# A change to a kernel

A Trainium2 kernel in raw Bass. Each change is traced through the code before it is run; then its result is given, and at the end why.

## The inputs

From the reference program:

~~~python
kernel_name = 'mk_early_fusion_embed_d2_tok_img1024_r4_9e9d65'
~~~

The reference program's inputs, by name, type and shape:

~~~text
x: float32 [32, 3, 128, 128]
x_txt: int32 [32, 128]
L0_tok_W: float32 [768, 256]
L0_tok_b: float32 [256]
L0_txt_weight: float32 [50257, 256]
L0_attn_wq: float32 [256, 256]
L0_attn_wk: float32 [256, 256]
L0_attn_wv: float32 [256, 256]
L0_ffn_w_up: float32 [1024, 256]
L0_ffn_w_down: float32 [256, 1024]
L1_attn_omega: float32 [1, 1, 512]
L1_attn_Win: float32 [1024, 256]
L1_attn_Wl: float32 [512, 512]
L1_attn_bl: float32 [512]
L1_attn_Wv: float32 [512, 512]
L1_attn_bv: float32 [512]
L1_attn_Wout: float32 [256, 512]
L1_ffn_router_indices: int32 [512, 2]
L1_ffn_routing_weights: float32 [512, 8]
L1_ffn_gate_up_proj: float32 [8, 256, 512]
L1_ffn_gate_up_proj_bias: float32 [8, 512]
L1_ffn_down_proj: float32 [8, 256, 256]
L1_ffn_down_proj_bias: float32 [8, 256]
~~~

## The kernel

This version passes the check below. Parts that the changes do not touch are left out, as marked.

~~~python
from contextlib import ExitStack
import concourse.bass as bass
from concourse import mybir
ALU = mybir.AluOpType
ACT = mybir.ActivationFunctionType
F32 = mybir.dt.float32
F32R = mybir.dt.float32r
I32 = mybir.dt.int32
U32 = mybir.dt.uint32
AX_X = mybir.AxisListType.X
P = 128
NB = 32
D = 256
DC = D // P
N_IMG = 64
N_TXT = 128
T = N_IMG + N_TXT
KP = 3 * 16 * 16
KPC = KP // P
FF = 1024
FC = FF // P
G = NB // 2
TILES = 3
GT = TILES * P
DI = 512
# ... lines 26 to 31 left out
MT = 512
LIMIT = 7.0
ALPHA = 1.702
def wait(eng, sem, count):
    if isinstance(count, int) and count <= 0:
        return
    eng.wait_ge(sem, count)
def settle(eng):
    eng.nop(nofuse=True)
# ... lines 41 to 43 left out
def part_a(nc, W, io, consts):
    with ExitStack() as ctx:
# ... lines 46 to 49 left out
        stage = sb("weight_stage", [P, 4 * DI])
        absum, abparts = sb("abs_sum", [P, 4]), sb("abs_sum_parts", [P, 32])
        half_alpha = sb("half_alpha", [P, 2])
        bias_tok = sb("patch_bias", [P, D])
        ids = sb("text_ids", [P, 2, 2], I32)
        tok_h, tok_l = sb("tokW_hi", [P, KPC, D], F32R), sb("tokW_lo", [P, KPC, D], F32R)
        qk_h, qk_l = sb("qk_hi", [P, DC, D], F32R), sb("qk_lo", [P, DC, D], F32R)
# ... lines 57 to 60 left out
        patches = sb("patches", [P, KPC, P])
        pat_h, pat_l = sb("patches_hi", [P, KPC, P], F32R), sb("patches_lo", [P, KPC, P], F32R)
        emb = sb("embedded", [P, 2, TILES, D])
# ... lines 64 to 67 left out
        tT_h, tT_l = sb("tT_hi", [P, DC, GT], F32R), sb("tT_lo", [P, DC, GT], F32R)
# ... lines 69 to 76 left out
        den2, scale2 = sb("ln2_den", [P, TILES]), sb("ln2_scale", [P, TILES])
        xn2 = sb("x2_normed", [P, TILES, D])
        x2_h, x2_l = sb("x2T_hi", [P, DC, GT], F32R), sb("x2T_lo", [P, DC, GT], F32R)
        act = sb("gelu_out", [P, DEEP, GT])
        sq = sb("gelu_sq", [P, DEEP, GT])
        warm, warm_gelu = sb("exp_table_warm", [P, 1]), sb("gelu_table_warm", [P, 1])
# ... lines 83 to 85 left out
        wq, wk = (flat_act[:, i * DC * D:(i + 1) * DC * D].rearrange("p (a b) -> p a b", a=DC) for i in range(2))
        tern_tmp = sq[:].rearrange("p a b -> p (a b)")[:, 0:1024]
        vec, soft = sb("channel_vectors", [P, 3, IC]), sb("softplus", [P, 7, IC])
        ms, rms = sb("rms_mean", [P, TILES]), sb("rms_root", [P, TILES])
        rden, rscale = sb("rms_den", [P, TILES]), sb("rms_scale", [P, TILES])
        ps = ctx.enter_context(nc.psum_tensor("psA", [P, 8, 512], F32))
# ... lines 92 to 100 stand in the diff
                pT_lo pv_done rinv_done h1_done ln2_stats ln2_aggr ln2_pair ln2_roots ln2_den ln2_scale ln2_out
                x2T_done x2_hi x2_lo up_done gelu_done sq_done ffn_hi ffn_lo ffn_lo_v sqsum_done ss_done ms_done rms_done
                warmed gelu_warmed rden_done rscale_done down_done h2_done stored
                vec_in c1 c2 c3 c4 c5 c6 c7 c8 rows_out raw_in""".split():
# ... lines 105 to 107 left out
        chunks = []
        for src, hi, lo in ((io["tokW"], tok_h, tok_l), (io["wvT"], wv_h, wv_l)):
            cols = flat(hi).shape[1]
            for a in range(0, cols, 1024):
                b = min(cols, a + 1024)
# ... lines 113 to 126 stand in the diff
                if prepare is not None and isinstance(g, int):
                    prepare(g)
                for kind, k in order:
                    off = offset.get(kind, 1)
                    if not isinstance(g, int) or 0 <= g + off < G:
                        piece(kind, k, g + off, (sl + off) % 2, half + (sl + off) // 2)
            for g in (-4, -3, -2, -1, 0, 1):
                step(g, g % 2, g // 2)
            with eng.Fori(1, G // 2 - 2) as half_:
                step(2 * half_, 0, half_)
# ... lines 137 to 144 stand in the diff
        lo_pool = [k for k in range(FC) if k not in lo_vector]
        def wait_lo(eng, n, k):
            if k < 0:
                n, k = n - 1, k + FC
            if isinstance(n, int) and n < 0:
                return
            if k in lo_vector:
                eng.wait_ge(s["ffn_lo_v"], len(lo_vector) * n + lo_vector.index(k) + 1)
            else:
                eng.wait_ge(s["ffn_lo"], len(lo_pool) * n + lo_pool.index(k) + 1)
# ... lines 155 to 192 stand in the diff
                    sp.wait_ge(s["h2_done"], TILES * (n + 1))
                    for j in range(2):
                        sp.dma_start(io["h2"][2 * n + j, 0:N_IMG, :],
                                     h[j * N_IMG:(j + 1) * N_IMG, sl, 0, :]).then_inc(s["stored"], 16)
                        sp.dma_start(io["h2"][2 * n + j, N_IMG:T, :], h[:, sl, 1 + j, :]).then_inc(s["stored"], 16)
            run(sp, piece, prepare)
            sp.wait_ge(s["rows_out"], 16)
            sp.wait_ge(s["raw_in"], 64)
            sp.wait_ge(s["stored"], 64 * G)
        @block.gpsimd
        def _(pool):
            nc.gpsimd.memset(mask[:], 0.0).then_inc(s["mask_zero"], 1)
            pool.wait_ge(s["mask_zero"], 1)
            nc.gpsimd.affine_select(out=mask[:, 0, :], in_=mask[:, 0, :], compare_op=ALU.is_ge, fill=MASKED,
                                    base=0, pattern=[[-1, D]], channel_multiplier=1).then_inc(s["mask_zero"], 1)
            pool.wait_ge(s["mask_zero"], 2)
            nc.gpsimd.affine_select(out=mask[:, 0, 0:N_IMG], in_=mask[:, 0, 0:N_IMG], compare_op=ALU.is_ge,
                                    fill=MASKED, base=N_IMG - 1, pattern=[[0, N_IMG]],
                                    channel_multiplier=-1).then_inc(s["mask_zero"], 1)
            nc.gpsimd.memset(mask[:, 1, N_IMG:2 * N_IMG], MASKED)
            nc.gpsimd.memset(mask[:, 2, 0:N_IMG], MASKED)
# ... lines 214 to 229 stand in the diff
                                            ALU.subtract).then_inc(s["ffn_lo"], 1)
                if kind == "patch_split":
                    pool.wait_ge(s["patch_hi"], n + 1)
                    nc.gpsimd.tensor_tensor(pat_l[:], patches[:], pat_h[:].bitcast(F32),
                                            ALU.subtract).then_inc(s["patch_lo"], 1)
                if kind == "root1":
                    pool.wait_ge(s["ln_aggr"], n + 1)
                    settle(pool)
                    nc.gpsimd.tensor_scalar(ve[:], moments[:, :, 1], LN_EPS, None, ALU.add).then_inc(s["ln_ve"], 1)
# ... lines 239 to 241 left out
                if kind == "rscale":
# ... lines 243 to 245 left out
                if kind == "root2":
                    pool.wait_ge(s["ln2_aggr"], n + 1)
                    settle(pool)
                    nc.gpsimd.tensor_scalar(pair[:, 0, :], moments2[:, :, 1], 0.0, None, ALU.add)
                    nc.gpsimd.tensor_scalar(pair[:, 1, :], moments2[:, :, 1], LN_EPS, None,
                                            ALU.add).then_inc(s["ln2_pair"], 1)
# ... lines 252 to 274 stand in the diff
                nc.scalar.activation(out, in_, ACT.Copy).then_inc(done, 1)
            def square(n, k):
                j = FC * n + k
# ... lines 278 to 280 left out
                    out = sqsum[:]
                else:
                    wait(sc, s["sqsum_done"], (FC - 1) * n + k - DEEP)
# ... lines 284 to 289 stand in the diff
                    wait_lo(sc, n, k - DEEP)
                    wait(sc, s["sq_done"], j + 1 - DEEP)
                    nc.scalar.activation(act[:, k % DEEP, :], ps[:, 6 + k % 2, 0:GT], ACT.Gelu).then_inc(s["gelu_done"], 1)
# ... lines 293 to 296 left out
                if kind == "exp_table":
                    wait(sc, s["warmed"], n)
                    nc.scalar.activation(warm[:], ones[:, 0:1], ACT.Exp).then_inc(s["warmed"], 1)
                if kind == "gelu_table":
                    wait(sc, s["gelu_warmed"], n)
                    nc.scalar.activation(warm_gelu[:], ones[:, 0:1], ACT.Gelu).then_inc(s["gelu_warmed"], 1)
                if kind == "exp":
# ... lines 304 to 309 left out
                if kind == "pT_split":
                    hi(pT_h[:], ps[:, 0:2, :].rearrange("p a b -> p (a b)")[:, 0:5 * P]
                       .rearrange("p (a b) -> p a b", a=5), s["pT_hi"], s["pT_done"], s["pv_done"], n)
                if kind == "x_split":
                    hi(xT_h[:], XT[:, :, 0:GT], s["x_hi"], s["xT_done"], s["v_done"], n)
                if kind == "t_split":
                    hi(tT_h[:], ps[:, 2:4, 0:GT], s["t_hi"], s["t_done"], s["score_done"], n)
                if kind == "v_split":
                    hi(v_h[:], VO[:, 0:TILES * D].rearrange("p (a b) -> p a b", a=TILES), s["v_hi"], s["v_done"],
                       s["pv_done"], n)
                if kind == "x2_split":
                    sc.wait_ge(s["x2T_done"], n + 1)
                    wait(sc, s["up_done"], FC * n)
                    nc.scalar.activation(x2_h[:], XT[:, :, 0:GT], ACT.Copy).then_inc(s["x2_hi"], 1)
            run(sc, piece, prepare)
        @block.vector
# ... lines 326 to 333 stand in the diff
                v.wait_ge(s["w_alpha_ps"], n + 1)
                nc.vector.tensor_scalar(half_alpha[:, n:n + 1], ps[:, 7, n:n + 1], 0.5 / (D * FF), None,
                                        ALU.mult).then_inc(s["w_alpha"], 1)
                v.wait_ge(s["w_alpha"], n + 1)
                for part in range(2):
# ... lines 339 to 348 stand in the diff
            def softplus():
                omega = vec[:, 0, :]
                v.wait_ge(s["vec_in"], 16)
                nc.vector.scalar_tensor_tensor(out=soft[:, 0, :], in0=omega, scalar=-1.0, in1=omega, op0=ALU.mult,
                                               op1=ALU.max).then_inc(s["c1"], 1)
                v.wait_ge(s["c2"], 1)
                nc.vector.tensor_scalar(soft[:, 2, :], soft[:, 1, :], 1.0, None, ALU.add).then_inc(s["c3"], 1)
                v.wait_ge(s["c3"], 1)
                v.wait_ge(s["c4"], 1)
                nc.vector.tensor_scalar(soft[:, 4, :], soft[:, 2, :], -1.0, None, ALU.add).then_inc(s["c5"], 1)
                v.wait_ge(s["c5"], 1)
                nc.vector.tensor_scalar(soft[:, 5, :], soft[:, 4, :], 0.0, None, ALU.is_equal).then_inc(s["c5"], 1)
                v.wait_ge(s["c5"], 2)
                nc.vector.tensor_tensor(soft[:, 4, :], soft[:, 4, :], soft[:, 5, :], ALU.add).then_inc(s["c5"], 1)
                nc.vector.tensor_tensor(soft[:, 3, :], soft[:, 3, :], soft[:, 5, :], ALU.add).then_inc(s["c5"], 1)
                v.wait_ge(s["c5"], 4)
                nc.vector.reciprocal(soft[:, 6, :], soft[:, 4, :]).then_inc(s["c6"], 1)
                nc.vector.tensor_tensor(soft[:, 2, :], soft[:, 1, :], soft[:, 3, :], ALU.mult).then_inc(s["c6"], 1)
                v.wait_ge(s["c6"], 2)
                nc.vector.tensor_tensor(soft[:, 0, :], soft[:, 2, :], soft[:, 6, :], ALU.mult).then_inc(s["c7"], 1)
                v.wait_ge(s["c7"], 1)
                nc.vector.scalar_tensor_tensor(out=soft[:, 1, :], in0=omega, scalar=0.0, in1=soft[:, 0, :], op0=ALU.max,
                                               op1=ALU.add).then_inc(s["c7"], 1)
# ... lines 372 to 391 stand in the diff
            def piece(kind, k, n, sl, half):
                if kind == "gelu":
                    j = FC * n + k
# ... lines 395 to 398 left out
                    if k in lo_vector:
                        v.wait_ge(s["ffn_hi"], j + 1)
                        nc.vector.tensor_tensor(act_l[:, k, :], act[:, k % DEEP, :], act_h[:, k, :].bitcast(F32),
                                                ALU.subtract).then_inc(s["ffn_lo_v"], 1)
                if kind == "add":
# ... lines 404 to 406 left out
                    nc.vector.tensor_tensor(sqsum[:], sqsum[:], sq[:, k % DEEP, :], ALU.add).then_inc(s["sqsum_done"], 1)
                if kind == "x_split":
                    lo(xT_l[:], XT[:, :, 0:GT], xT_h[:].bitcast(F32), s["x_hi"], s["x_lo"], n)
                if kind == "t_split":
                    lo(tT_l[:], ps[:, 2:4, 0:GT], tT_h[:].bitcast(F32), s["t_hi"], s["t_lo"], n)
                if kind == "v_split":
                    lo(v_l[:], VO[:, 0:TILES * D].rearrange("p (a b) -> p a b", a=TILES), v_h[:].bitcast(F32),
                       s["v_hi"], s["v_lo"], n)
                if kind == "x2_split":
                    lo(x2_l[:], XT[:, :, 0:GT], x2_h[:].bitcast(F32), s["x2_hi"], s["x2_lo"], n)
                if kind == "pT_split":
# ... lines 418 to 427 stand in the diff
                    v.wait_ge(s["score_done"], n + 1)
                    wait(v, s["pT_done"], n)
                    settle(v)
                    for i in range(TILES):
                        last = nc.vector.tensor_tensor_reduce(prob[:, i, :], SC[:, i * D:(i + 1) * D], mask[:, i, :],
                                                              1.0, MASKED, ALU.add, ALU.max, rowmax[:, i:i + 1])
                    last.then_inc(s["max_done"], 1)
                    v.wait_ge(s["max_done"], n + 1)
                    nc.vector.tensor_scalar(negmax[:], rowmax[:], -1.0, None, ALU.mult).then_inc(s["negmax_done"], 1)
                if kind == "emb":
                    v.wait_ge(s["tok_done"], n + 1)
                    wait(v, s["h1_done"], n - 1)
                    nc.vector.tensor_tensor(emb[:, sl, 0, :], ps[:, 2, 0:D], bias_tok[:], ALU.add).then_inc(s["emb_img"], 1)
                    v.wait_ge(text_in[sl], 32 * (half + 1))
                    v.wait_ge(s["emb_img"], n + 1)
                    for i in range(TILES):
                        last = nc.vector.bn_stats(stats[:, i, :], emb[:, sl, i, :])
                    last.then_inc(s["ln_stats"], 1)
                    v.wait_ge(s["ln_stats"], n + 1)
                    settle(v)
# ... lines 448 to 450 left out
                if kind == "apply1":
# ... lines 452 to 458 left out
                if kind == "ss":
                    v.wait_ge(s["ss_done"], n + 1)
                    nc.vector.tensor_scalar(ms[:], ps[:, 5, D:D + TILES], 1.0 / FF, None, ALU.mult).then_inc(s["ms_done"], 1)
                if kind == "h1":
# ... lines 463 to 469 left out
                    last.then_inc(s["h1_done"], 1)
                    v.wait_ge(s["h1_done"], n + 1)
# ... lines 472 to 479 left out
                if kind == "rscale":
                    v.wait_ge(s["rms_done"], n + 1)
                    nc.vector.tensor_scalar(rden[:], rms[:], RMS_EPS, None, ALU.add).then_inc(s["rden_done"], 1)
                    v.wait_ge(s["rden_done"], n + 1)
                    nc.vector.reciprocal(rscale[:], rden[:]).then_inc(s["rscale_done"], 1)
                if kind == "scale2":
                    v.wait_ge(s["ln2_roots"], n + 1)
                    nc.vector.scalar_tensor_tensor(out=den2[:], in0=roots[:, 1, :], scalar=RMS_EPS, in1=roots[:, 0, :],
                                                   op0=ALU.mult, op1=ALU.add).then_inc(s["ln2_den"], 1)
                    v.wait_ge(s["ln2_den"], n + 1)
                    nc.vector.reciprocal(scale2[:], den2[:]).then_inc(s["ln2_scale"], 1)
                    v.wait_ge(s["ln2_scale"], n + 1)
                    wait(v, s["x2T_done"], n)
                    for i in range(TILES):
                        last = nc.vector.tensor_scalar(xn2[:, i, :], h[:, sl, i, :], moments2[:, i, 0:1],
                                                       scale2[:, i:i + 1], ALU.subtract, ALU.mult)
                    last.then_inc(s["ln2_out"], 1)
                if kind == "h2":
# ... lines 498 to 500 left out
                    nc.vector.scalar_tensor_tensor(out=h[:, sl, k, :], in0=ps[:, 6 + k // 2, (k % 2) * D:(k % 2 + 1) * D],
                                                   scalar=rscale[:, k:k + 1], in1=h[:, sl, k, :], op0=ALU.mult,
                                                   op1=ALU.add).then_inc(s["h2_done"], 1)
# ... lines 504 to 517 stand in the diff
                return last
            def three(lh, ll, rh, rl, chunks_):
                return [t for k in chunks_ for t in ((lh(k), rh(k)), (lh(k), rl(k)), (ll(k), rh(k)))]
            def turn(x, done):
                for i in range(TILES):
                    for c in range(DC):
                        last = nc.tensor.transpose(XT[:, c, i * P:(i + 1) * P], x[:, i, c * P:(c + 1) * P], ident[:])
                last.then_inc(done, 1)
            def keys(x, k, i):
                if i < 2:
# ... lines 528 to 533 stand in the diff
                                     stop=True).then_inc(s["w_alpha_ps"], 1)
                if kind == "up":
                    if k < 2:
                        wait(pe, s["h2_done"], TILES * n - 1 + k)
                        pe.wait_ge(s["x2_lo"], n + 1)
                        if isinstance(n, int) and n == 0 and k == 0:
                            pe.wait_ge(s["w_sum"], 4)
                    else:
                        pe.wait_ge(s["gelu_done"], FC * n + k - 1)
                    w = up_w[:]
                    product(ps[:, 6 + k % 2, 0:GT],
                            [(w[:, kk, k * P:(k + 1) * P], x[:, kk, :]) for kk in range(DC) for x in (x2_h, x2_l)]
                            ).then_inc(s["up_done"], 1)
                if kind == "down":
                    if k < 2:
                        pe.wait_ge(s["gelu_done"], FC * n + 7)
                    else:
                        pe.wait_ge(s["gelu_done"], FC * n + FC)
                    for c in range(FC):
                        if k == 0:
                            wait_lo(pe, n, c)
                        for x in (act_h, act_l):
                            last = nc.tensor.matmul(ps[:, 6 + k // 2, (k % 2) * D:(k % 2 + 1) * D],
                                                    x[:, c, k * P:(k + 1) * P], dn_w[:, c, :],
                                                    start=(c == 0 and x is act_h), stop=(c == FC - 1 and x is act_l))
                    if k > 0:
                        last.then_inc(s["down_done"], 1)
                if kind == "ss":
                    pe.wait_ge(s["sqsum_done"], (FC - 1) * (n + 1))
                    pe.wait_ge(s["h1_done"], existing(n + 1))
                    for i in range(TILES):
                        last = nc.tensor.matmul(ps[:, 5, D + i:D + i + 1], sqsum[:, i * P:(i + 1) * P], ones[:, 0:1],
                                                start=True, stop=True)
                    last.then_inc(s["ss_done"], 1)
                if kind == "tok":
                    pe.wait_ge(s["patch_lo"], n + 1)
                    wait(pe, s["max_done"], n)
                    if isinstance(n, int) and n == 0:
                        pe.wait_ge(s["w_lo"], 2)
                    product(ps[:, 2, 0:D], three(lambda c: pat_h[:, c, :], lambda c: pat_l[:, c, :],
                                                 lambda c: tok_h[:, c, :], lambda c: tok_l[:, c, :],
                                                 range(KPC))).then_inc(s["tok_done"], 1)
                if kind == "xT":
# ... lines 577 to 579 left out
                if kind == "t":
                    pe.wait_ge(s["x_lo"], n + 1)
                    pe.wait_ge(s["emb_img"], n + 1)
                    if isinstance(n, int) and n == 0:
                        pe.wait_ge(s["qk_ready"], 2)
# ... lines 585 to 590 left out
                if kind == "v":
                    pe.wait_ge(s["x_lo"], n + 1)
                    wait(pe, s["h1_done"], n)
                    wait(pe, s["ms_done"], n - 1)
                    if isinstance(n, int) and n == 0:
                        pe.wait_ge(s["w_lo"], 3)
# ... lines 597 to 602 left out
                if kind == "score":
                    pe.wait_ge(s["t_lo"], n + 1)
                    for i in range(TILES):
                        last = product(SC[:, i * D:(i + 1) * D],
                                       three(lambda c: tT_h[:, c, i * P:(i + 1) * P],
                                             lambda c: tT_l[:, c, i * P:(i + 1) * P],
                                             lambda c: keys(xT_h, c, i), lambda c: keys(xT_l, c, i), range(DC)))
                    last.then_inc(s["score_done"], 1)
                if kind == "pT":
# ... lines 612 to 618 left out
                if kind == "pv":
# ... lines 620 to 625 left out
                                           (pT_h[:, blk, :], v_h[:, kt, :]), (pT_h[:, blk, :], v_l[:, kt, :]),
                                           (pT_l[:, blk, :], v_h[:, kt, :]))])
                    last.then_inc(s["pv_done"], 1)
                if kind == "x2T":
# ... lines 630 to 636 stand in the diff
    SQRT_HALF = 0.5 ** 0.5
    with ExitStack() as ctx:
        def sb(name, shape, dt=F32):
            return ctx.enter_context(nc.sbuf_tensor(name, shape, dt))
        ident, ones, halfpow = consts.ident, consts.ones, consts.halfpow
        nat = sb("B_Win_rows", [P, IC, D])
        in_h, in_l = sb("Win_hi", [P, DC, 2 * DI], F32R), sb("Win_lo", [P, DC, 2 * DI], F32R)
        l_h, l_l = sb("Wl_Win_hi", [P, DC, DI], F32R), sb("Wl_Win_lo", [P, DC, DI], F32R)
        v_h, v_l = sb("Wv_Win_hi", [P, DC, DI], F32R), sb("Wv_Win_lo", [P, DC, DI], F32R)
# ... lines 646 to 656 left out
        x_h, x_l = sb("B_x_hi", [P, 2, DC, P], F32R), sb("B_x_lo", [P, 2, DC, P], F32R)
# ... lines 658 to 661 left out
        stage = sb("B_stage", [P, 2, 4, DI])
# ... lines 663 to 668 left out
        ps = ctx.enter_context(nc.psum_tensor("psB", [P, 8, 512], F32))
# ... lines 670 to 709 left out
        def _(sp):
            def load(j):
                wait_stored(sp, j - R_RES)
                sp.dma_start(res[:, j % R_RES, :], io["h2"][:, 4 * j:4 * j + 4, :]).then_inc(res_in[j % 8], 16)
            for j in range(2):
                load(j)
            sp.dma_start(rows[:].rearrange("p k c -> p (k c)"),
                         W.rows.to_broadcast([P, 3 * DI])).then_inc(s["rows_in"], 16)
            for j in range(2, 4):
                load(j)
            for i in range(FIRST, LAST):
                if has(i - 2):
# ... lines 722 to 724 left out
                    sp.dma_start(io["out"][:, 4 * j:4 * j + 4, :], res[:, j % R_RES, :]).then_inc(stored[j % 4], 16)
                if has(i + 9):
                    load(i + 9)
                if has(i + 2):
# ... lines 729 to 733 left out
                    for g in range(IC):
                        sp.dma_start(ring[g * NB:(g + 1) * NB, j % R_RING].rearrange("b r w c -> b (r w c)"),
                                     stage[:, j % 2, :, g * P:(g + 1) * P]).then_inc(arrived[j % 4], 16)
# ... lines 737 to 739 left out
        def _(pool):
            def weight_lo(n):
                lo, hi, raw = ((in_l[:, 0], in_h[:, 0], W.raw_in[:, 0]), (in_l[:, 1], in_h[:, 1], W.raw_in[:, 1]),
                               (out_l[:], out_h[:], W.raw_out[:]))[n]
                pool.wait_ge(s["w_hi"], n + 1)
                nc.gpsimd.tensor_tensor(lo, raw, hi.bitcast(F32), ALU.subtract).then_inc(s["w_lo"], 1)
            for i in range(FIRST, LAST):
                if has(i - 1):
# ... lines 748 to 750 left out
                    nc.gpsimd.tensor_tensor(y[:, j % 2], ring[:, j % R_RING, :, GATE, :], hs[:, j % 2],
                                            ALU.mult).then_inc(s["y"], 1)
# ... lines 753 to 758 left out
                if has(i + 1):
# ... lines 760 to 762 left out
                    nc.gpsimd.tensor_tensor(lu[:, j % 2], ring[:, j % R_RING, :, LAM, :], ring[:, j % R_RING, :, U, :],
                                            ALU.mult).then_inc(s["lu"], 1)
                if has(i + 5):
# ... lines 766 to 768 left out
                    nc.gpsimd.tensor_scalar(nmean[:], moments[:, 0:1], -1.0, None, ALU.mult).then_inc(s["ve"], 1)
# ... lines 770 to 774 left out
                    nc.gpsimd.tensor_tensor(shift[:, j % 2:j % 2 + 1], nmean[:], rstd[:, j % 2:j % 2 + 1],
                                            ALU.mult).then_inc(s["shift"], 1)
# ... lines 777 to 787 left out
        def _(sc):
            nc.scalar.activation(warm[:], ones[:, 0:1], ACT.Tanh)
            for h in range(2):
                sc.wait_ge(s["nat_ps"], h + 1)
                nc.scalar.activation(nat[:, 2 * h:2 * h + 2, :].rearrange("p a b -> p (a b)"), ps[:, STATE + h, :],
                                     ACT.Copy).then_inc(s["nat_ready"], 1)
            for c in range(DC):
                nc.scalar.activation(in_h[:, c], W.raw_in[:, c], ACT.Copy).then_inc(s["w_hi"], 1)
            def merged(n):
                sc.wait_ge(s["m_ps"], n + 1)
                nc.scalar.activation((l_h, v_h)[n // 2][:, n % 2, :], ps[:, MERGE[n], :], ACT.Copy).then_inc(s["m_hi"], 1)
            def prefill_l(j):
                wait(sc, s["u"], j)
                nc.scalar.activation(ps[:, bank("l", j), :], l_row, ACT.Copy).then_inc(s["bias_l"], 1)
            for i in range(FIRST, LAST):
                if has(i + 2):
# ... lines 804 to 806 left out
                    nc.scalar.activation(th_z[:], ps[:, bank("z", j), :], ACT.Tanh, scale=0.5).then_inc(s["tanh_z"], 1)
                if has(i + 3):
# ... lines 809 to 812 left out
                    nc.scalar.activation(ps[:, bank("v", j), :], v_row, ACT.Copy).then_inc(s["bias_v"], 1)
                if has(i - 1):
# ... lines 815 to 817 left out
                    nc.scalar.activation(hs[:, j % 2].rearrange("p a b -> p (a b)"), ps[:, STATE + j % 2, :],
                                         ACT.Copy).then_inc(s["hs"], 1)
                if has(i + 3):
                    j = i + 3
                    sc.wait_ge(s["l"], j + 1)
                    nc.scalar.activation(ps[:, bank("l", j), :], ps[:, bank("l", j), :], ACT.Tanh,
                                         scale=0.5).then_inc(s["tanh_l"], 1)
                if has(i + 4):
                    j = i + 4
                    wait(sc, s["xT"], j - 1)
                    sc.wait_ge(s["shift"], j + 1)
                    nc.scalar.activation(xn[:, j % 2, :], res[:, j % R_RES, :], ACT.Identity,
                                         scale=rstd[:, j % 2:j % 2 + 1],
# ... lines 831 to 837 left out
                if has(i - 1):
# ... lines 839 to 841 left out
                    nc.scalar.activation(y_h[:, j % 2].rearrange("p a b -> p (a b)"), ps[:, TURN, :],
                                         ACT.Copy).then_inc(s["y_hi"], 1)
                if has(i + 4):
                    j = i + 4
                    wait(sc, s["z"], j - 1)
                    sc.wait_ge(s["xT"], j + 1)
                    nc.scalar.activation(x_h[:, j % 2], XT, ACT.Copy).then_inc(s["x_hi"], 1)
                if i == -4:
# ... lines 850 to 854 left out
                    nc.scalar.activation(out_h[:], W.raw_out[:], ACT.Copy).then_inc(s["w_hi"], 1)
                    merged(2)
                    merged(3)
                if has(i + 3):
# ... lines 859 to 861 left out
                    nc.scalar.activation(stage[:, j % 2, U, :], ps[:, bank("v", j), :], ACT.Copy,
                                         scale=rs[:, j % 2:j % 2 + 1]).then_inc(s["u"], 1)
                    sc.wait_ge(s["log_decay"], j + 1)
                    nc.scalar.activation(stage[:, j % 2, LAM, :], u2[:], ACT.Exp).then_inc(s["lam"], 1)
# ... lines 866 to 868 left out
        def _(v):
            nc.vector.tensor_reduce(first[:], ident[:, 0:P:4], AX_X, ALU.add).then_inc(s["first_sum"], 1)
            v.wait_ge(s["first_sum"], 1)
            nc.vector.tensor_scalar(first[:], first[:], -1.0, 1.0, ALU.mult, ALU.add).then_inc(s["first_ready"], 1)
# ... lines 873 to 875 left out
            def merged(n):
                hi, lo = ((l_h, l_l), (v_h, v_l))[n // 2]
                v.wait_ge(s["m_hi"], n + 1)
                nc.vector.tensor_tensor(lo[:, n % 2, :], ps[:, MERGE[n], :], hi[:, n % 2, :].bitcast(F32),
                                        ALU.subtract).then_inc(s["m_lo"], 1)
            def ahead(t):
# ... lines 882 to 886 left out
                nc.vector.tensor_tensor_reduce(prod[:], ring[:, j % R_RING, k, U, :], previous(j, k), 1.0, 0.0, ALU.mult,
                                               ALU.add, part[:, t % 2:t % 2 + 1]).then_inc(s["scan"], 1)
                nc.vector.tensor_tensor(state(j, k), ring[:, j % R_RING, k, LAM, :], previous(j, k),
                                        ALU.mult).then_inc(s["scan"], 1)
                v.wait_ge(s["scan"], decayed(t))
                nc.vector.tensor_tensor(state(j, k), state(j, k), ring[:, j % R_RING, k, DRIVE, :],
                                        ALU.subtract).then_inc(s["scan"], 1)
            def step(i, k):
# ... lines 895 to 901 left out
                nc.vector.scalar_tensor_tensor(out=state(i, k), in0=lu[:, i % 2, k, :], scalar=dot[:, t % 2:t % 2 + 1],
                                               in1=state(i, k), op0=ALU.mult, op1=ALU.add).then_inc(s["scan"], 1)
# ... lines 904 to 966 left out
        def _(pe):
# ... lines 968 to 974 left out
            def merge(n):
# ... lines 976 to 1056 left out
def part_c(nc, io, consts):
    MQ = MT // P
    SLOTS = 4
    with ExitStack() as ctx:
# ... lines 1061 to 1074 left out
        raw = sb("C_raw", [P, 2, 6 * D])
        w_h, w_l = sb("C_w_hi", [P, SLOTS, 6 * D], F32R), sb("C_w_lo", [P, SLOTS, 6 * D], F32R)
        gate, up, si, glu = (sb("C_" + x, [P, 2, MT]) for x in ("gate", "up", "silu", "glu"))
        a_h, a_l = sb("C_act_hi", [P, 2, 2, MT], F32R), sb("C_act_lo", [P, 2, 2, MT], F32R)
        ps = ctx.enter_context(nc.psum_tensor("psC", [P, 8, 512], F32))
# ... lines 1080 to 1083 left out
        with nc.Block() as clearing:
            @clearing.sync
            def _(sp):
# ... lines 1087 to 1093 left out
        def _(sp):
# ... lines 1095 to 1105 left out
        def _(pool):
# ... lines 1107 to 1123 left out
        def _(sc):
# ... lines 1125 to 1147 left out
        def _(v):
# ... lines 1149 to 1220 left out
        def _(pe):
# ... lines 1222 to 1244 left out
            def down(e):
# ... lines 1246 to 1267 left out
def program(nc, io):
    with ExitStack() as ctx:
        consts, W = Names(), Names()
        def sb(name, shape, dt=F32):
            return ctx.enter_context(nc.sbuf_tensor(name, shape, dt))
        consts.ident, consts.ones = sb("ident", [P, P]), sb("ones", [P, P])
        consts.halfpow = sb("half_powers", [P, 2, 4])
        W.raw_in, W.raw_out = sb("raw_Win", [P, DC, 2 * DI]), sb("raw_Wout", [P, IC, D])
        W.raw_l, W.raw_v = sb("raw_Wl", [P, IC, DI]), sb("raw_Wv", [P, IC, DI])
        W.rows = nc.dram_tensor("channel_rows", (1, 3 * DI), F32, kind="Internal").ap()
        zeroed = ctx.enter_context(nc.semaphore("ident_zeroed"))
        made = ctx.enter_context(nc.semaphore("consts_made"))
        with nc.Block() as block:
            @block.gpsimd
            def _(pool):
# ... lines 1283 to 1293 left out
def kernel(x, x_txt, L0_tok_W, L0_tok_b, L0_txt_weight, L0_attn_wq, L0_attn_wk, L0_attn_wv, L0_ffn_w_up,
# ... lines 1295 to 1327 left out
    io, ins = {}, {}
    for name, a in arrays.items():
        a = np.ascontiguousarray(np.asarray(a))
        ins[f"in_{name}"] = a
        io[name] = nc.dram_tensor(f"in_{name}", a.shape, mybir.dt.from_np(a.dtype), kind="ExternalInput").ap()
    io["wq"] = io["wq"].rearrange("p (k n) -> p k n", k=DC)
    io["wk"] = io["wk"].rearrange("p (k n) -> p k n", k=DC)
    io["h2"] = nc.dram_tensor("layer0_out", (NB, T, D), F32, kind="Internal").ap()
    io["out"] = nc.dram_tensor("out_dram", (NB, T, D), F32, kind="ExternalOutput").ap()
# ... lines 1337 to 1339 left out
~~~

## The check

Each version is built for the chip and then run in the instruction-level simulator with its race detector on. The run must end, and the outputs must be finite and agree with the reference within bounds. A version can fail by a data race, a semaphore race, a deadlock, NaN or inf, wrong values, a read of memory that it has not written, or a refusal by the build. The simulator fills memory that was never written with NaN and refuses most reads of bytes that still belong to an earlier tile. The race detector takes semaphore waits and drains, with what follows from them, as order. Queue order serves between TensorE's matmuls and transposes, except in the row-tile case below; on another engine it does not order a compute instruction's write after an earlier compute instruction's read, whatever the distance. It also counts as data races, when nothing orders them, two engines on one PSUM bank and 32-partition quadrant, reads included; two matmuls from different row tiles of one tiling mode into one bank and quadrant; and two Pool instructions in which different Q7 cores both read or both write the same 16 partitions, the cores being counted from each operand's start partition. A wait on an engine's compute instruction covers its earlier compute instructions. Most reads of SBUF or PSUM bytes last written under another tensor's name are refused, padding included.

## Change 1, to the kernel above

~~~diff
--- before.py
+++ after.py
@@ -92,9 +92,10 @@
         XT = ps[:, 0:2, :]
         SC = ps[:, 2:4, :].rearrange("p a b -> p (a b)")
         VO = ps[:, 4:6, :].rearrange("p a b -> p (a b)")
+        MERGED = ps[:, 4, :].rearrange("p (a b) -> p a b", a=DC)
         ident, ones, halfpow = consts.ident, consts.ones, consts.halfpow
         s = {}
-        for name in """tern_in stage_in0 stage_in1 ids_in0 ids_in1 w_hi w_lo w_abs_parts w_abs w_alpha w_alpha_ps w_sum w_sign const_in mask_zero mask_ready
+        for name in """tern_in0 tern_in1 stage_in0 stage_in1 ids_in0 ids_in1 w_hi w_lo w_abs_parts w_abs w_alpha w_alpha_ps w_sum w_sign const_in mask_zero mask_ready
                 merge_ps qk_in qk_ready
                 patch_in patch_hi patch_lo tok_done emb_img text_in0 text_in1 ln_stats ln_aggr ln_ve ln_rstd ln_out xT_done
                 x_hi x_lo t_done t_hi t_lo v_done v_hi v_lo score_done max_done negmax_done exp_done pT_done pT_hi
@@ -113,14 +114,14 @@
                 chunks.append((src[:, a:b], flat(hi)[:, a:b], flat(lo)[:, a:b], b - a))
         tern = [(io["upT"], 0, flat(up_w)), (io["downT"], 1, flat(dn_w))]
         block = ctx.enter_context(nc.Block())
-        order = """ids_load exp gelu_table tok ternary.0 up.0 up.1 pT patch_split patch_load emb pT_split root1 gelu.0 gelu.1 v
-                v_split apply1 up.2 up.3 gelu.2 add.1 up.4 pv gelu.3 add.2 xT gelu.4 up.5 x_split ternary.1
-                gelu.5 up.6 add.3 up.7 gelu.6 gelu.7 exp_table t h1 root2 gather t_split add.4 add.5
-                down.0 down.1 score scale2 add.6 add.7 x2T down.2 max ss x2_split rscale
+        order = """ids_load exp gelu_table tok merge up.0 up.1 pT patch_split patch_load emb pT_split root1 gelu.0 gelu.1 v
+                v_split apply1 qk_split up.2 up.3 gelu.2 add.1 up.4 pv gelu.3 add.2 xT gelu.4 up.5 x_split
+                gelu.5 up.6 add.3 up.7 gelu.6 gelu.7 exp_table t h1 root2 gather t_split ternary.0 add.4 add.5
+                down.0 down.1 score ternary.1 scale2 add.6 add.7 x2T down.2 max ss x2_split rscale
                 h2.0 h2.1 h2.2""".split()
         order = [(w.split(".")[0], int((w + ".0").split(".")[1])) for w in order]
         offset = {"up": 0, "gelu": 0, "add": 0, "down": 0, "ss": 0, "rscale": 0, "h2": 0, "tok": 2, "emb": 2, "root1": 2, "apply1": 2,
-                  "xT": 2, "x_split": 2, "t": 2, "t_split": 2, "score": 2, "max": 2, "ternary": 2, "patch_load": 4, "ids_load": 3,
+                  "xT": 2, "x_split": 2, "t": 2, "t_split": 2, "score": 2, "max": 2, "ternary": 2, "merge": 2, "qk_split": 2, "patch_load": 4, "ids_load": 3,
                   "patch_split": 3, "gather": 3}
         def run(eng, piece, prepare=None):
             def step(g, sl, half):
@@ -137,8 +138,7 @@
                 step(2 * half_ + 1, 1, half_)
             for g in range(G - 4, G):
                 step(g, g % 2, g // 2)
-        chunks_of = {-3: (0, 1, 2)}
-        tern_of = {-2: (0, 1)}
+        chunks_of = {-3: (0, 1)}
         def existing(n):
             return min(n + 1, G) if isinstance(n, int) else n + 1
         lo_vector = ()
@@ -155,38 +155,42 @@
         stage_in = [s["stage_in0"], s["stage_in1"]]
         text_in = [s["text_in0"], s["text_in1"]]
         ids_in = [s["ids_in0"], s["ids_in1"]]
-        stage_half = [stage[:, 0:1024], stage[:, 1024:2048]]
+        stage_at = (0, 1024, 1536)
+        raw_tern = [W.raw_l[:].rearrange("p a b -> p (a b)"), W.raw_v[:].rearrange("p a b -> p (a b)")]
+        tern_in = [s["tern_in0"], s["tern_in1"]]
         @block.sync
         def _(sp):
             def prepare(g):
                 if g == -4:
+                    sp.dma_start(ids[:, 0, :], io["ids"][0]).then_inc(ids_in[0], 16)
+                if g == G - 4:
                     sp.dma_start(vec[:], io["vectors"]).then_inc(s["vec_in"], 16)
-                if g == 1:
+                if g == G - 1:
                     sp.wait_ge(s["c8"], 1)
                     sp.dma_start(W.rows[0].rearrange("(k m p) -> p k m", p=P, k=3), vec[:],
                                  allow_slow_non_contiguous=True).then_inc(s["rows_out"], 16)
                 if g == G - 4:
+                    sp.wait_ge(s["w_sum"], 4)
                     for a, b in ((W.raw_in, io["WinT"]), (W.raw_l, io["WlT"]), (W.raw_v, io["WvT"]), (W.raw_out, io["WoutT"])):
                         sp.dma_start(a[:].rearrange("p a b -> p (a b)"), b).then_inc(s["raw_in"], 16)
-                for n in chunks_of.get(g, ()):
-                    src, _, _, cols = chunks[n]
-                    if n >= 2:
-                        sp.wait_ge(s["w_lo"], n - 1)
-                    sp.dma_start(stage_half[n % 2][:, 0:cols], src).then_inc(stage_in[n % 2], 16)
                 if g == -3:
+                    def chunk(n):
+                        src, _, _, cols = chunks[n]
+                        sp.dma_start(stage[:, stage_at[n]:stage_at[n] + cols], src).then_inc(stage_in[n % 2], 16)
+                    chunk(0)
+                    chunk(1)
                     sp.dma_start(wq, io["wq"]).then_inc(s["qk_in"], 16)
                     sp.dma_start(wk, io["wk"]).then_inc(s["qk_in"], 16)
                     sp.dma_start(bias_tok[:], io["tokb"]).then_inc(s["const_in"], 16)
-                for n in tern_of.get(g, ()):
-                    sp.wait_ge(s["w_lo"], 3)
-                    wait(sp, s["w_sum"], 2 * n)
-                    sp.dma_start(stage[:], tern[n][0]).then_inc(s["tern_in"], 16)
+                    chunk(2)
+                    for n in range(2):
+                        sp.dma_start(raw_tern[n], tern[n][0]).then_inc(tern_in[n], 16)
             def piece(kind, k, n, sl, half):
                 if kind == "patch_load":
                     wait(sp, s["patch_lo"], n)
                     wait(sp, s["patch_hi"], n)
                     sp.dma_start(patches[:], io["patches"][n]).then_inc(s["patch_in"], 16)
-                if kind == "ids_load":
+                if kind == "ids_load" and not (isinstance(n, int) and n == 0):
                     wait(sp, text_in[sl], 32 * half)
                     sp.dma_start(ids[:, sl, :], io["ids"][n]).then_inc(ids_in[sl], 16)
                 if kind == "h2" and k == TILES - 1:
@@ -214,16 +218,21 @@
             nc.gpsimd.affine_select(out=mask[:, 1:3, P:2 * P], in_=mask[:, 1:3, P:2 * P], compare_op=ALU.is_ge,
                                     fill=MASKED, base=0, pattern=[[0, 2], [-1, P]],
                                     channel_multiplier=1).then_inc(s["mask_ready"], 1)
+            def gather(n, sl, half):
+                pool.wait_ge(ids_in[sl], 16 * (half + 1))
+                wait(pool, s["h1_done"], n - 1)
+                settle(pool)
+                for j in range(2):
+                    pool.indirect_dma_start(
+                        emb[:, sl, 1 + j, :], None, io["table"],
+                        bass.IndirectOffsetOnAxis(ap=ids[:, sl, j:j + 1], axis=0),
+                    ).then_inc(text_in[sl], 16)
+            def prepare(g):
+                if g == -4:
+                    gather(0, 0, 0)
             def piece(kind, k, n, sl, half):
-                if kind == "gather":
-                    pool.wait_ge(ids_in[sl], 16 * (half + 1))
-                    wait(pool, s["h1_done"], n - 1)
-                    settle(pool)
-                    for j in range(2):
-                        pool.indirect_dma_start(
-                            emb[:, sl, 1 + j, :], None, io["table"],
-                            bass.IndirectOffsetOnAxis(ap=ids[:, sl, j:j + 1], axis=0),
-                        ).then_inc(text_in[sl], 16)
+                if kind == "gather" and not (isinstance(n, int) and n == 0):
+                    gather(n, sl, half)
                 if kind == "gelu" and k in lo_pool:
                     pool.wait_ge(s["ffn_hi"], FC * n + k + 1)
                     nc.gpsimd.tensor_tensor(act_l[:, k, :], act[:, k % DEEP, :], act_h[:, k, :].bitcast(F32),
@@ -252,23 +261,23 @@
                     pool.wait_ge(s["ln2_pair"], n + 1)
                     nc.gpsimd.tensor_tensor(roots[:], pair[:], halfpow[:, 0:1, 0:TILES].to_broadcast([P, 2, TILES]),
                                             ALU.pow).then_inc(s["ln2_roots"], 1)
-            run(pool, piece)
+            run(pool, piece, prepare)
         @block.scalar
         def _(sc):
             def prepare(g):
-                if g == -2:
+                if g == G - 1:
                     sc.wait_ge(s["c1"], 1)
                     nc.scalar.activation(soft[:, 1, :], soft[:, 0, :], ACT.Exp, scale=-1.0).then_inc(s["c2"], 1)
                     sc.wait_ge(s["c3"], 1)
                     nc.scalar.activation(soft[:, 3, :], soft[:, 2, :], ACT.Ln).then_inc(s["c4"], 1)
+                    wait(sc, s["gelu_warmed"], G)
+                    nc.scalar.activation(warm_gelu[:], ones[:, 0:1], ACT.Gelu)
                 for n in chunks_of.get(g, ()):
-                    _, hi_, _, cols = chunks[n]
-                    sc.wait_ge(stage_in[n % 2], 16 * (n // 2 + 1))
-                    nc.scalar.activation(hi_, stage_half[n % 2][:, 0:cols], ACT.Copy).then_inc(s["w_hi"], 1)
-                if g == -3:
-                    sc.wait_ge(s["merge_ps"], 1)
-                    nc.scalar.activation(qk_h[:], SC[:, 0:DC * D].rearrange("p (a b) -> p a b", a=DC), ACT.Copy,
-                                         scale=float(D) ** -0.5).then_inc(s["qk_ready"], 1)
+                    chunk_hi(n)
+            def chunk_hi(n):
+                _, hi_, _, cols = chunks[n]
+                sc.wait_ge(stage_in[n % 2], 16 * (n // 2 + 1))
+                nc.scalar.activation(hi_, stage[:, stage_at[n]:stage_at[n] + cols], ACT.Copy).then_inc(s["w_hi"], 1)
             def hi(out, in_, done, got, freed, n):
                 sc.wait_ge(got, n + 1)
                 wait(sc, freed, n)
@@ -284,6 +293,10 @@
                     out = sq[:, k % DEEP, :]
                 nc.scalar.activation(out, act[:, k % DEEP, :], ACT.Square).then_inc(s["sq_done"], 1)
             def piece(kind, k, n, sl, half):
+                if kind == "qk_split" and isinstance(n, int) and n == 0:
+                    sc.wait_ge(s["merge_ps"], 1)
+                    nc.scalar.activation(qk_h[:], MERGED, ACT.Copy, scale=float(D) ** -0.5).then_inc(s["qk_ready"], 1)
+                    chunk_hi(2)
                 if kind == "gelu":
                     j = FC * n + k
                     sc.wait_ge(s["up_done"], j + 1)
@@ -326,8 +339,9 @@
         def _(v):
             def ternary(n):
                 out = tern[n][2]
-                v.wait_ge(s["tern_in"], 16 * (n + 1))
-                nc.vector.tensor_reduce(abparts[:], stage[:].rearrange("p (a b) -> p a b", a=32), AX_X, ALU.add,
+                raw = raw_tern[n]
+                v.wait_ge(tern_in[n], 16)
+                nc.vector.tensor_reduce(abparts[:], raw.rearrange("p (a b) -> p a b", a=32), AX_X, ALU.add,
                                         apply_absolute_value=True).then_inc(s["w_abs_parts"], 1)
                 v.wait_ge(s["w_abs_parts"], n + 1)
                 nc.vector.tensor_reduce(absum[:, n:n + 1], abparts[:], AX_X, ALU.add).then_inc(s["w_abs"], 1)
@@ -339,10 +353,10 @@
                     col = slice(1024 * part, 1024 * part + 1024)
                     k = 2 * n + part
                     wait(v, s["w_sum"], k)
-                    nc.vector.tensor_scalar(tern_tmp, stage[:, col], -1.0, half_alpha[:, n:n + 1], ALU.mult,
+                    nc.vector.tensor_scalar(tern_tmp, raw[:, col], -1.0, half_alpha[:, n:n + 1], ALU.mult,
                                             ALU.is_gt).then_inc(s["w_sign"], 1)
                     v.wait_ge(s["w_sign"], k + 1)
-                    last = nc.vector.scalar_tensor_tensor(out=out[:, col], in0=stage[:, col],
+                    last = nc.vector.scalar_tensor_tensor(out=out[:, col], in0=raw[:, col],
                                                           scalar=half_alpha[:, n:n + 1], in1=tern_tmp,
                                                           op0=ALU.is_gt, op1=ALU.subtract)
                     last.then_inc(s["w_sum"], 1)
@@ -372,20 +386,24 @@
                 v.wait_ge(s["c7"], 2)
                 nc.vector.tensor_scalar(vec[:, 0, :], soft[:, 1, :], -C_DECAY / 2, None, ALU.mult).then_inc(s["c8"], 1)
             def prepare(g):
+                if g == G - 1:
+                    softplus()
+                if g == -3:
+                    patch_hi(0)
+                for n in chunks_of.get(g, ()):
+                    chunk_lo(n)
                 if g == -2:
-                    softplus()
-                for n in chunks_of.get(g, ()):
-                    _, hi_, lo_, cols = chunks[n]
-                    v.wait_ge(s["w_hi"], n + 1)
-                    nc.vector.tensor_tensor(lo_, stage_half[n % 2][:, 0:cols], hi_.bitcast(F32),
-                                            ALU.subtract).then_inc(s["w_lo"], 1)
-                if g == -3:
-                    v.wait_ge(s["qk_ready"], 1)
-                    nc.vector.scalar_tensor_tensor(out=qk_l[:], in0=SC[:, 0:DC * D].rearrange("p (a b) -> p a b", a=DC),
-                                                   scalar=float(D) ** -0.5, in1=qk_h[:].bitcast(F32), op0=ALU.mult,
-                                                   op1=ALU.subtract).then_inc(s["qk_ready"], 1)
                     v.wait_ge(s["const_in"], 16)
                     v.wait_ge(s["mask_ready"], 1)
+            def chunk_lo(n):
+                _, hi_, lo_, cols = chunks[n]
+                v.wait_ge(s["w_hi"], n + 1)
+                nc.vector.tensor_tensor(lo_, stage[:, stage_at[n]:stage_at[n] + cols], hi_.bitcast(F32),
+                                        ALU.subtract).then_inc(s["w_lo"], 1)
+            def patch_hi(n):
+                v.wait_ge(s["patch_in"], 16 * (n + 1))
+                wait(v, s["tok_done"], n)
+                nc.vector.tensor_copy(pat_h[:], patches[:]).then_inc(s["patch_hi"], 1)
             def lo(out, in_, hi_, got, done, n):
                 v.wait_ge(got, n + 1)
                 nc.vector.tensor_tensor(out, in_, hi_, ALU.subtract).then_inc(done, 1)
@@ -418,10 +436,14 @@
                     lo(pT_l[:], ps[:, 0:2, :].rearrange("p a b -> p (a b)")[:, 0:5 * P]
                        .rearrange("p (a b) -> p a b", a=5), pT_h[:].bitcast(F32), s["pT_hi"], s["pT_lo"], n)
                     nc.vector.reciprocal(rinv[:], rowsum[:]).then_inc(s["rinv_done"], 1)
-                if kind == "patch_split":
-                    v.wait_ge(s["patch_in"], 16 * (n + 1))
-                    wait(v, s["tok_done"], n)
-                    nc.vector.tensor_copy(pat_h[:], patches[:]).then_inc(s["patch_hi"], 1)
+                if kind == "qk_split" and isinstance(n, int) and n == 0:
+                    v.wait_ge(s["qk_ready"], 1)
+                    nc.vector.scalar_tensor_tensor(out=qk_l[:], in0=MERGED, scalar=float(D) ** -0.5,
+                                                   in1=qk_h[:].bitcast(F32), op0=ALU.mult,
+                                                   op1=ALU.subtract).then_inc(s["qk_ready"], 1)
+                    chunk_lo(2)
+                if kind == "patch_split" and not (isinstance(n, int) and n == 0):
+                    patch_hi(n)
                 if kind == "ternary" and isinstance(n, int) and n == 0:
                     ternary(k)
                 if kind == "max":
@@ -504,14 +526,6 @@
             run(v, piece, prepare)
         @block.tensor
         def _(pe):
-            def prepare(g):
-                if g == -3:
-                    pe.wait_ge(s["qk_in"], 32)
-                    for m in range(DC):
-                        for k in range(DC):
-                            last = nc.tensor.matmul(SC[:, m * D:(m + 1) * D], wq[:, k, m * P:(m + 1) * P], wk[:, k, :],
-                                                    start=(k == 0), stop=(k == DC - 1))
-                    last.then_inc(s["merge_ps"], 1)
             def product(out, terms):
                 for n, (a, b) in enumerate(terms):
                     last = nc.tensor.matmul(out, a, b, start=(n == 0), stop=(n == len(terms) - 1))
@@ -528,6 +542,13 @@
                     return x[:, k, 0:2 * P]
                 return x[:, k, :].rearrange("p (t c) -> p t c", t=TILES)[:, 0:3:2, :]
             def piece(kind, k, n, sl, half):
+                if kind == "merge" and isinstance(n, int) and n == 0:
+                    pe.wait_ge(s["qk_in"], 32)
+                    for m in range(DC):
+                        for c in range(DC):
+                            last = nc.tensor.matmul(MERGED[:, m, :], wq[:, c, m * P:(m + 1) * P], wk[:, c, :],
+                                                    start=(c == 0), stop=(c == DC - 1))
+                    last.then_inc(s["merge_ps"], 1)
                 if kind == "ternary" and isinstance(n, int) and n == 0:
                     pe.wait_ge(s["w_abs"], k + 1)
                     nc.tensor.matmul(ps[:, 7, k:k + 1], ones[:], absum[:, k:k + 1], start=True,
@@ -630,7 +651,7 @@
                     pe.wait_ge(s["ln2_out"], n + 1)
                     pe.wait_ge(s["x_lo"], existing(n + 1))
                     turn(xn2, s["x2T_done"])
-            run(pe, piece, prepare)
+            run(pe, piece)
 def part_b(nc, W, io, consts):
     TT = T // 4
     R_RES, R_RING = 12, 4
~~~

### Trace

1. The hunks, in order.
   - Names: adds `MERGED = ps[:, 4, :]` (bank 4). `tern_in` becomes `tern_in0 tern_in1`.
   - Order: adds `merge` and `qk_split` (offset 2) and moves the ternary pieces later in the step.
   - Tables: `chunks_of` is now `{-3: (0, 1)}`, and `tern_of` goes.
   - SP: `stage_at = (0, 1024, 1536)`. Raw ternary weights land in `W.raw_l` and `W.raw_v`. ids 0 load at g=-4, vectors at G-4, rows at G-1. `raw_in` loads wait on `w_sum`. Chunk loads lose their `w_lo` wait.
   - Pool: gather 0 moves to `prepare(-4)`.
   - Scalar: softplus moves to G-1 with a Gelu table warm. `chunk_hi(2)` moves into `qk_split`.
   - Vector: ternary reads `raw`, `patch_hi(0)` moves to `prepare(-3)`, and `chunk_lo(2)` and `qk_l` move into `qk_split`.
   - PE: the merge becomes a piece that writes `MERGED`.

2. Chunk sizes. `tokW` has KPC*D = 6*256 = 1536 columns, so chunk 0 has 1024 and chunk 1 has 512. `wvT` has DC*D = 512, so chunk 2 has 512. The stage ranges are 0:1024, 1024:1536 and 1536:2048. The stage is 4*DI = 2048 wide. The ranges are disjoint and fit, so no bytes of `stage` are reused.

3. Is bank 4 free for the merge? At g=-2 the pieces with n=0 are those of offset 2. `v` has offset 1 and first runs at g=-1. `tok` uses bank 2 and xT uses banks 0 and 1. Scalar reads `MERGED` after `merge_ps` 1 and increments `qk_ready`. Vector waits for `qk_ready` 1 before its own read, so the two engines do not meet in bank 4. The first write of `VO` waits for `w_lo` 3, which comes from `chunk_lo(2)`. That follows the `qk_l` instruction on Vector, and a wait on an engine's compute instruction covers its earlier compute instructions. Scalar's read lies behind `qk_ready` 1. Closed. Each merge output has 256 fp32 columns of one bank, and the two groups run one after the other. The Trainium skill's PSUM page warns only about groups open at once in a bank and quadrant.

4. Does the step at g=-2 deadlock? PE `tok` 0 needs `patch_lo` 1 and `w_lo` 2. `patch_hi(0)` runs in Vector's `prepare(-3)` after `patch_in` 16, whose load SP issues in its g=-4 step. Pool then gives `patch_lo`. Chunks 0 and 1 give `w_lo` 2 in Vector's `prepare(-3)`. PE then merges, Scalar's `qk_split` makes `qk_h` and the high half of chunk 2, and Vector follows. Vector's `patch_hi(1)` waits for `patch_in` 32 and `tok_done` 1, and neither depends on its later work. `t` waits for `qk_ready` 2, which follows from `qk_split`. No cycle.

5. Ternary. `raw_tern[n]` is IC*DI wide. Vector views it as 32 groups and slices two parts of 1024, so 2048 columns are expected, as the DMA has. Vector waits for `tern_in[n]` 16, and each semaphore has one DMA. PE writes `ps[:, 7, 0]` after `w_abs` 1. Vector reads it after `w_alpha_ps` 1, before the `w_abs` 2 that lets PE write column 1. `tern_tmp` lies in `sq`, first needed by the squares at g=0. The first `up` waits for `w_sum` 4. The later load over `raw_l` and `raw_v` also waits for `w_sum` 4, behind both parts' reads. Closed.

6. wq and wk lie in `act`. They land at g=-3, and the merge at g=-2 reads them after `qk_in` 32. Those are the only two DMAs on it, so only the full total is used. The first `gelu` writes `act` after `up_done`, an increment PE issues behind the merge. Closed.

7. ids and gather. SP loads `ids[:, 0, :]` at g=-4 with `ids_in[0]` to 16, and Pool's `gather(0, 0, 0)` waits for 16. Both pieces skip n=0, so the counts stay: `text_in[0]` reaches 32 after gather 0. `ids_load` 2 waits for `text_in[0]` 32. Closed.

8. Softplus at G-1. Scalar's `prepare(G-1)` waits for c1 from Vector's `prepare(G-1)`, and Vector waits for c2 and c4 from Scalar. SP waits for c8 in its own `prepare(G-1)`. Vectors load at G-4 without a wait. `gelu_table` has offset 1, so its last n is G-1 at g=G-2 and `gelu_warmed` reaches G, which the new wait names. No cycle.

9. Stage semaphores. SP in `prepare(-3)` now issues `chunk(0)`, `chunk(1)`, wq, wk, `bias_tok`, then `chunk(2)`. Each chunk does `.then_inc(stage_in[n % 2], 16)`, so chunks 0 and 2 both increment `stage_in0`. Is any wait between them? The removed lines had `if n >= 2: sp.wait_ge(s["w_lo"], n - 1)`. For chunk 2 that meant `w_lo` 1, which follows Vector's wait for `w_hi` 1 and so Scalar's wait on `stage_in0`. The new `chunk(n)` has no wait, and nothing in `prepare(-3)` between the calls is one.

10. What reads `stage_in0`? `chunk_hi(0)` does `sc.wait_ge(stage_in[n % 2], 16 * (n // 2 + 1))`, that is 16, and then reads `stage[:, 0:1024]`. `chunk_hi(2)` waits for 32. With both DMAs in flight the semaphore counts single engine completions. Nine of chunk 0 and seven of chunk 2 also make 16, while part of chunk 0 has not landed. The skill's DMA page states this case: two DMAs in flight that share one semaphore let an intermediate count pass early, and completion is not FIFO per issuing engine. Does being issued on the same SP queue save it? That page says the same queue is no order, since the sixteen engines finish independently.

11. Could another wait hold `chunk(2)` back until Scalar has passed 16? SP's g=-4 step holds `patch_load` 0, whose waits have n=0 and are skipped by `wait`. Even a wait there would precede `chunk(0)`. So nothing orders `chunk(2)`'s increments after Scalar's wait for 16. The suspicion stands. The wait for 32 is sound, because 32 is the full total of both. `stage_in1` has only chunk 1 and is sound.

12. Weighing. Banks, buffer reuse, counts and the order of pieces close. The unordered pair of increments on `stage_in0` exists on every schedule, because it needs only the missing wait. It is met in the prologue, at Scalar's first chunk wait. Its consequence, a read of chunk 0 before it lands, is also a possible data race, but the wait that different increments can meet is the fault itself. The forecast is a semaphore race on `stage_in0`. The remaining doubt is whether the detector takes the increments of two SP DMAs as ordered.

Verdict before the run: it fails with a semaphore race (chance of passing: 14 in 100).

### Result

The version failed with a semaphore race.

~~~text
SemaphoreRace: Activation (I-672) waits for semaphore $104 A_stage_in0 >= 16, which can be met by SP (I-78) (incremented it to 16) and also by SP (I-83) (incremented it to 32): on hardware the wait may pass after either.
~~~

## Trying a fix

Steps 9 to 11 found this fault: I-78 and I-83 are the loads of `chunk(0)` and `chunk(2)`, and I-672 is Scalar's wait for 16 on `A_stage_in0`. `chunk(2)` must follow that wait; `w_hi` 1 proves it without another semaphore, and placed last it holds back no ternary load.

~~~diff
--- before.py
+++ after.py
@@ -183,7 +183,8 @@
                     sp.dma_start(wk, io["wk"]).then_inc(s["qk_in"], 16)
                     sp.dma_start(bias_tok[:], io["tokb"]).then_inc(s["const_in"], 16)
-                    chunk(2)
                     for n in range(2):
                         sp.dma_start(raw_tern[n], tern[n][0]).then_inc(tern_in[n], 16)
+                    sp.wait_ge(s["w_hi"], 1)
+                    chunk(2)
             def piece(kind, k, n, sl, half):
                 if kind == "patch_load":
~~~

Scalar increments `w_hi` to 1 only after its wait for 16, so chunk 2's increments now come after that wait. Scalar needs only chunk 0 to get there, so no cycle arises, and `chunk_hi(2)` still counts 32. Each ternary load keeps its own semaphore. The main risk is a second fault elsewhere in this large change, hidden by the early stop; the traced counts for ids, gather and softplus close. Chance of passing: 82 in 100.

The patched version passed the check.

The run confirms the step 9 to 11 diagnosis; the patched version was not run on a chip. The patch cures the fault: the wait for `w_hi` 1 puts `chunk(2)` behind Scalar's wait for 16. It gives up the overlap of chunk 2's load with chunk 0's load and high-half copy, and SP's later issues also wait. A separate semaphore for chunk 2 would be another place to mend.

## Why change 1 failed

An increment that a wait did not count is safe when it is ordered after that wait or after the increments that the wait counted. Chunk 2's was neither. Before the change, the wait for `w_lo` 1 protected it. The Trainium skill's DMA page supports the rule: two DMAs in flight on one semaphore can fill a count early. A chip could therefore read part of chunk 0 stale (not run).

The trace in hindsight. The forecast was right. Steps 9 to 11 decided it and hold. Step 2 took the width 512 of `wvT`, and step 5 the width of `raw_tern`, with the shape of `wv_h` and the value of IC in left-out lines. The fault depends on neither width beyond there being a chunk 2, which `chunk(2)` shows. The failing run settles the doubt of step 12: the detector does not treat the two SP DMAs' increments as ordered merely because one queue issues them. The patched version, which adds a wait between them, passed.

To carry over. When a change gives each DMA its own buffer range and drops the reuse wait, check whether that wait also kept a second DMA's increments on the same semaphore ordered after the wait for the first count, or after all the increments which that wait counts.
